# A change to a kernel

A Trainium2 kernel in raw Bass. Each change is traced through the code before it is run; then its result is given, and at the end why.

## The inputs

From the reference program:

~~~python
kernel_name = 'mk_gnn_resnorm_d2_gnn_r32_7b82ed'
~~~

The reference program's inputs, by name, type and shape:

~~~text
x: float32 [3125, 64]
src: int32 [100000]
dst: int32 [100000]
edge_attr_64: float32 [100000, 64]
edge_attr_9: float32 [100000, 9]
L0_gnn_u: float32 [64, 64]
L0_gnn_W1: float32 [192, 64]
L0_gnn_b1: float32 [64]
L0_gnn_W2: float32 [64, 64]
L0_gnn_b2: float32 [64]
L1_gnn_Wq: float32 [64, 128]
L1_gnn_Cqk: float32 [64, 9, 128]
L1_gnn_Cv: float32 [64, 9, 128]
L1_gnn_k_w1: float32 [64, 64]
L1_gnn_k_b1: float32 [64]
L1_gnn_k_w2: float32 [64, 128]
L1_gnn_k_b2: float32 [128]
L1_gnn_v_w1: float32 [64, 64]
L1_gnn_v_b1: float32 [64]
L1_gnn_v_w2: float32 [64, 128]
L1_gnn_v_b2: float32 [128]
L1_gnn_W_out: float32 [128, 64]
L1_gnn_W_self: float32 [64, 64]
L1_gnn_gamma: float32 [64]
L1_gnn_beta: float32 [64]
~~~

## The kernel

This version passes the check below. Parts that the changes do not touch are left out, as marked.

~~~python
from contextlib import ExitStack
import concourse.bass as bass
from concourse import mybir
ALU = mybir.AluOpType
ACT = mybir.ActivationFunctionType
AX_X = mybir.AxisListType.X
F32 = mybir.dt.float32
BF16 = mybir.dt.bfloat16
F32R = mybir.dt.float32r
I32 = mybir.dt.int32
P = 128
N = 3125
D = 64
NT = (N + P) // P
NP = NT * P
E = 100000
G = 512
NG = -(-E // G)
EP = NG * G
NK = EP // P
S = 9
SP3 = 3 * S
NJ = 5
CK, CV, NW = 0, NJ, 2 * NJ
H = 8
DH = 16
O = H * DH
RW = O + H
W = 2048
# ... lines 30 to 37 stand in the diff
SORT2 = 12
FAR = 3.0e38
EPS = 1e-5
def gnn_two_layers(nc, a, out):
    ctx = ExitStack()
    with ctx:
        def sb(name, shape, dt=F32):
            return ctx.enter_context(nc.sbuf_tensor(name, shape, dt))
        def sem(name):
            return ctx.enter_context(nc.semaphore(name))
        def dram(name, shape, dt=F32):
            return nc.dram_tensor(name, shape, dt, kind="Internal").ap()
        keep_d = dram("keep_d", [EP], BF16)
        reset_d = dram("reset_d", [EP], BF16)
        sh3_d = dram("sh3_d", [3, S, EP], BF16)
        aggrow_d = dram("aggrow_d", [EP, D])
        xtab_d = dram("xtab_d", [NP, 2 * D])
        qtab_d = dram("qtab_d", [NP, O])
        nrow_d = dram("nrow_d", [EP, RW])
        rows_s = dram("rows_s", [EP, RSW])
# ... lines 58 to 63 stand in the diff
        upper = sb("upper", [P, P])
        lower = sb("lower", [P, P])
        ones = sb("ones", [P, P])
        sel_f = sb("sel_f", [SP3, NJ * P])
        sel = sb("sel", [SP3, NJ, P], BF16)
# ... lines 69 to 76 left out
        w1u = sb("w1u", [D, D])
        b1 = sb("b1", [D, 1])
        u0 = sb("u0", [D, 1])
# ... lines 80 to 83 left out
        wself = sb("wself", [D, D])
        gamma = sb("gamma", [D, 1])
# ... lines 86 to 91 stand in the diff
        xa_t = sb("xa_t", [P, NP])
        h_t = sb("h_t", [D, NP])
# ... lines 94 to 99 stand in the diff
        so_lo, so_bc, so_prod = (free[:, i * P:(i + 1) * P] for i in range(3))
        so_hi = free[:, 3 * P:3 * P + NT]
# ... lines 102 to 105 left out
        so_pos = sb("so_pos", [P, 1], I32)
        bad_col = sb("bad_col", [P, 1])
        bad = sb("bad", [1, 1], I32)
# ... lines 109 to 111 left out
        b1e = sb("b1e", [D, 1])
        epst = sb("epst", [P, 1])
        bnc = sb("bnc", [D, 8])
        early_ctx = ExitStack()
        def early(name, shape, dt=F32):
            return early_ctx.enter_context(nc.sbuf_tensor(name, shape, dt))
        d_prev = early("d_prev", [P, NK], I32)
# ... lines 119 to 135 stand in the diff
        shf = early("shf", [S * SC, SW])
        shp = early("shp", [S * SC, SW], BF16)
        ea_all = early("ea_all", [P, 2 * W])
        ea_c = ea_all[0:D, :].rearrange("d (b w) -> d b w", b=2)
        q_r = ea_all[:, 0:NT * O].rearrange("p (t o) -> p t o", t=NT)
        keep_c = early("keep_c", [D, 2, W], BF16)
        run_c = early("run_c", [D, 2, W])
# ... lines 143 to 170 left out
        bank = [ctx.enter_context(nc.psum_tensor(f"bank{i}", [P, G], F32)) for i in range(8)]
# ... lines 172 to 185 left out
        so3_ps = sem("so3_ps")
        so3 = sem("so3")
# ... lines 188 to 194 stand in the diff
        sh_in = sem("sh_in")
        x_in = sem("x_in")
        flags_done = sem("flags_done")
        flags_out = sem("flags_out")
        split_done = sem("split_done")
        split_step = sem("split_step")
# ... lines 201 to 210 stand in the diff
        chunk_ps = sem("chunk_ps")
        chunk_row = sem("chunk_row")
# ... lines 213 to 215 left out
        b1e_ps = sem("b1e_ps")
        b1e_ok = sem("b1e_ok")
# ... lines 218 to 275 left out
        zeroed = sem("zeroed")
# ... lines 277 to 283 left out
        bn_sqrt = sem("bn_sqrt")
        y_ps = sem("y_ps")
# ... lines 286 to 293 stand in the diff
                   (wt[0:D, CV + 4, :], a["c_v"][8 * D:9 * D, :]), (wt[D:P, CV + 4, :], a["c_v"][8 * D:9 * D, :]),
                   (w1kv[:, 0:D], a["k_w1"]), (w1kv[:, D:P], a["v_w1"]),
                   (w2kv[0:D, :], a["k_w2"]), (w2kv[D:P, :], a["v_w2"]),
                   (b1kv[0:D, :], a["k_b1"]), (b1kv[D:P, :], a["v_b1"]), (b2k, a["k_b2"]), (b2v, a["v_b2"]),
                   (w1, a["w1"][0:P, :]), (w1u, a["w1"][P:P + D, :]), (b1, a["b1"]), (u0, a["u0"]),
                   (w2, a["w2"]), (b2, a["b2"]), (wq, a["wq"]), (wout, a["wout"]), (wself, a["wself"]),
                   (gamma, a["gamma"]), (beta, a["beta"])]
        ALL_WEIGHTS = 16 * len(WEIGHTS)
        def live(g):
            return not isinstance(g, int) or 0 <= g < NG
# ... lines 304 to 314 left out
        def carry(ins, s, n):
            return ins.wait_op(s, n, "sem-ge")
        def arrived(eng, ring, g, b, per=16):
            n = len(ring)
            if isinstance(g, int):
# ... lines 320 to 322 left out
        def loads_and_stores(sp, edges_t):
            sp.dma_start(x_r[:, :, 0:D], a["x"].rearrange("(t p) d -> p t d", p=P)).then_inc(x_in, 16)
# ... lines 325 to 330 stand in the diff
                if not isinstance(c, int) or c >= 2:
                    sp.wait_ge(chunk_run, c - 1)
                sp.dma_start(ea_c[:, b, :], edges_t[:, bass.ds(lo, W)]).then_inc(chunk_in[b], 16)
                sp.dma_start(keep_c[:, b, :],
                             keep_d[bass.ds(lo, W)].rearrange("(o w) -> o w", o=1).to_broadcast([D, W])
                             ).then_inc(chunk_in[b], 16)
            def store_chunk(c, b):
                sp.wait_ge(chunk_row, c * 2 + 2)
                sp.dma_start(aggrow_d[bass.ds(c * W, W), :].rearrange("(p j) d -> p (j d)", p=P),
# ... lines 340 to 351 left out
            for half in range(2):
                sp.dma_start(xtab_d[:, half * D:(half + 1) * D].rearrange("(t p) d -> p t d", p=P),
                             x1_r[:, :, :]).then_inc(tab_out, 16)
# ... lines 355 to 357 left out
            for part in range(3):
                sp.wait_ge(split_out[part], 16)
            def load_rs(g, b):
                used(sp, mx_ok, g)
                used(sp, dmr_ok, g)
                sp.dma_start(rs[:, b, :], reset_d[bass.ds(g * G, G)].rearrange("(o w) -> o w", o=1)
                             .to_broadcast([P, G])).then_inc(rs_in[b], 16)
            def load_edge(g, b):
                used(sp, shb_ps, g, NJ)
                used(sp, hid_ps, g)
                sp.dma_start(ea[:, b, :], edges_t[:, bass.ds(g * G, G)]).then_inc(ea_in[b], 16)
# ... lines 369 to 383 left out
        def _(sp):
            sp.dma_start(d_prev[:, :], a["dst_lin"][0:EP].rearrange("(p c) -> p c", p=P)).then_inc(dlin_in, 16)
# ... lines 386 to 393 stand in the diff
                with sp.Fori(0, NK) as k:
                    sp.dma_start(so_row[:, 0:D], a["ea_rows"][bass.ds(k * P, P), :]).then_inc(so_row_in, 16)
                    sp.dma_start(so_row[:, D:D + S], a["sh_rows"][bass.ds(k * P, P), :]).then_inc(so_row_in, 16)
                    for col, name in ((RS_SRC, "src_col"), (RS_DST, "dst_col")):
                        sp.dma_start(so_row[:, col:col + 1].bitcast(I32), a[name][bass.ds(k * P, P), :]
                                     ).then_inc(so_row_in, 16)
                    sp.wait_ge(so_placed, k * 16 + 16)
                    carry(sp.nop(nofuse=True), bad_ok, 1)
                with sp.Fori(0, NK) as k:
                    sp.dma_start(so_row, rows_s[bass.ds(k * P, P), :]).then_inc(so3_in, 16)
                    sp.wait_ge(so3, k * 3 + 3)
                    carry(sp.nop(nofuse=True), bad_ok, 1)
                    sp.dma_start(ea_s[:, bass.ds(k * P, P)], so_turn[0:D, :]).then_inc(so3_out, 16)
                    sp.dma_start(sh_s[:, bass.ds(k * P, P)], so_turn[D:D + S, :]).then_inc(so3_out, 16)
                    sp.dma_start(dst_s[bass.ds(k * P + 1, P)].rearrange("(p o) -> p o", o=1),
                                 so_row[:, RS_DST:RS_DST + 1].bitcast(I32)).then_inc(so3_out, 16)
# ... lines 410 to 413 left out
                sp.dma_start(d_prev[:, :], dst_s[0:EP].rearrange("(p c) -> p c", p=P)).then_inc(resorted, 16)
                sp.dma_start(d_this[:, :], dst_s[1:EP + 1].rearrange("(p c) -> p c", p=P)).then_inc(resorted, 16)
# ... lines 416 to 421 left out
            sp.dma_start(out.rearrange("(t p) d -> p t d", p=P), r_r[:, :, :]).then_inc(stored, 16)
            sp.wait_ge(stored, 16)
        @block.gpsimd
# ... lines 425 to 430 stand in the diff
            with pool.If(unsorted == 1):
                with pool.Fori(0, NK) as k:
                    pool.wait_ge(so2, k * SORT2 + (SORT2 - 1))
                    pool.wait_ge(so_row_in, k * 64 + 64)
# ... lines 435 to 440 stand in the diff
            for t in range(NT):
                pool.indirect_dma_start(x_r[:, t, D:2 * D], None, aggrow_d[:, :],
                                        bass.IndirectOffsetOnAxis(ap=end_i[:, t:t + 1], axis=0)).then_inc(agg_in, 16)
            pool.wait_ge(tab_out, 48)
            for part in range(3):
                pool.wait_ge(split_out[part], 16)
            for scanned in (mx, num, den):
                pool.memset(scanned[:, 1, G - 1:G], 0.0).then_inc(zeroed, 1)
            pool.wait_ge(tabs_in, 32)
            def gather(g, b, rows, ring, table, index, picked, picks, read):
                if not isinstance(g, int) or g >= 4:
                    arrived(pool, ring, g - 4, b, 64)
                pool.tensor_copy(picked[:, b, :], index[:, bass.ds(g * 4, 4)]).then_inc(picks, 1)
# ... lines 454 to 466 left out
            def shift(g, b):
                pool.wait_ge(mx_ok, g + 1)
                used(pool, den_ok, g)
                pool.tensor_tensor(dm[:, b, 1:G], mx[:, b, 0:G - 1], mx[:, b, 1:G], ALU.subtract).then_inc(dm_ok, 1)
# ... lines 471 to 474 left out
                pool.tensor_tensor(dm[:, b, :], dm[:, b, :], rs[:, b, :], ALU.add).then_inc(dmr_ok, 1)
# ... lines 476 to 488 left out
            for t in range(NT):
                pool.indirect_dma_start(end_rows[:, t, :], None, nrow_d[:, :],
                                        bass.IndirectOffsetOnAxis(ap=end_i[:, t:t + 1], axis=0)).then_inc(nrow_in, 16)
# ... lines 492 to 497 stand in the diff
            act.wait_ge(sh_in, 16)
            for part in range(3):
                if part > 0:
                    act.wait_ge(split_step, part)
                    act.wait_ge(split_out[part - 1], 16)
                act.activation(shp[:, :], shf[:, :], ACT.Copy).then_inc(split_done, 1)
                act.wait_ge(split_done, part + 1)
                act.dma_start(sh3_d[part].rearrange("s (c w) -> (s c) w", c=SC), shp[:, :]
                              ).then_inc(split_out[part], 16)
# ... lines 507 to 522 left out
            act.wait_ge(b1e_ok, 1)
# ... lines 524 to 569 left out
            def rows(g, b, h):
# ... lines 571 to 578 left out
            def body(t, b, q):
# ... lines 580 to 593 left out
                if live(t - 2):
                    rows(t - 2, b, 1)
# ... lines 596 to 598 left out
            for n, (lo, w) in enumerate(NODE_BLOCKS):
# ... lines 600 to 602 left out
            act.activation(bnc[:, 3:4], bnc[:, 2:3], ACT.Sqrt, scale=1.0 / N, bias=epst[0:D, :]).then_inc(bn_sqrt, 1)
            act.wait_ge(ln, LN_STEPS + 5)
# ... lines 605 to 615 stand in the diff
                    pe.wait_ge(so1, k * 3 + 2)
                    pe.matmul(bank[0][0:NT, 0:P], so_hi, so_lo, start=True, stop=True).then_inc(so1_ps, 1)
                pe.wait_ge(so_off, 2)
                pe.matmul(bank[0][0:NT, 0:1], upper[0:NT, 0:NT], so_cum[:, P - 1:P], start=True, stop=True
                          ).then_inc(so_off_ps, 1)
                pe.wait_ge(so_off, 5)
                with pe.Fori(0, NK) as k:
                    pe.wait_ge(so2, k * SORT2 + 4)
                    pe.transpose(bank[0][0:NT, 0:P], so_hi, ident[:, :])
                    pe.transpose(bank[1][:, 0:P], so_bc, ident[:, :]).then_inc(so2_turned, 1)
                    pe.wait_ge(so2, k * SORT2 + 5)
                    pe.matmul(bank[2][:, 0:P], so_hit, so_cum, start=True, stop=True)
                    pe.matmul(bank[3][0:NT, 0:P], so_hi, so_lo, start=True, stop=True).then_inc(so2_ps, 1)
# ... lines 629 to 640 stand in the diff
                    used(pe, chunk_row, c, 2)
                    for j in range(8):
# ... lines 643 to 667 stand in the diff
                for t in range(lo // P, (lo + w) // P):
                    tr = pe.transpose(bank[n][:, t * P - lo:(t + 1) * P - lo], x_r[:, t, :], ident[:, :])
                tr.then_inc(xat_ps, 1)
            for n, (lo, w) in enumerate(NODE_BLOCKS):
                pe.wait_ge(xat_ok, n + 1)
                pe.matmul(bank[n][0:D, 0:w], w1[:, :], xa_t[:, lo:lo + w], start=True, stop=True).then_inc(h1_ps, 1)
            for n, (lo, w) in enumerate(NODE_BLOCKS):
# ... lines 675 to 677 left out
            for b, tiles in ROW_TILES:
                for j, t in enumerate(tiles):
                    tr = pe.transpose(bank[b][:, j * D:(j + 1) * D], h_t[:, t * P:(t + 1) * P], ident[0:D, 0:D])
                tr.then_inc(rr_ps, 1)
            pe.wait_ge(x1_ok, 1)
            for n, (lo, w) in enumerate(NODE_BLOCKS):
                for t in range(lo // P, (lo + w) // P):
                    tr = pe.transpose(bank[n][0:D, t * P - lo:(t + 1) * P - lo], x1_r[:, t, :], ident[:, :])
                tr.then_inc(x1t_ps, 1)
            for n, (lo, w) in enumerate(NODE_BLOCKS):
                pe.wait_ge(x1t_ok, n + 1)
                for t in range(lo // P, (lo + w) // P):
                    mm = pe.matmul(bank[n][:, t * P - lo:(t + 1) * P - lo], x1_t[:, t * P:(t + 1) * P], wq[:, :],
                                   start=True, stop=True)
                mm.then_inc(q_ps, 1)
# ... lines 693 to 695 left out
            def x_turn(g, q):
# ... lines 697 to 700 left out
                for k in range(4):
                    tr = pe.transpose(ps_xw[:, k * P:(k + 1) * P], xg[:, q, k, :], ident[:, :])
                tr.then_inc(xt_ps, 1)
# ... lines 704 to 708 left out
            def q_turn(g, q):
# ... lines 710 to 714 left out
                for k in range(4):
                    tr = pe.transpose(ps_qa[:, k * P:(k + 1) * P], qg[:, q, k, :], ident[:, :])
                tr.then_inc(qt_ps, 1)
# ... lines 718 to 750 left out
            def scores(g, b):
                pe.wait_ge(kq_ok, g + 1)
                pe.wait_ge(qt_ok, g + 3 if not isinstance(g, int) or g + 3 <= NG else NG)
                pe.matmul(ps_qa[:, :], headones[:, :], kq[:, b, :], start=True, stop=True).then_inc(att_ps, 1)
            def row_turn(g, b, h):
# ... lines 756 to 759 left out
                for i in range(2):
                    j = 2 * h + i
                    pe.transpose(ps_r[:, i * O:(i + 1) * O], num[:, b, bass.ds(j, P, 4)], ident[:, :])
                    mm = pe.matmul(ps_r[:, 2 * O + i * H:2 * O + (i + 1) * H], den[:, b, bass.ds(j, P, 4)],
                                   ident[:, bass.ds(0, H, DH)], start=True, stop=True)
                mm.then_inc(row_ps, 1)
# ... lines 766 to 792 left out
            for n, (lo, w) in enumerate(NODE_BLOCKS):
                for t in range(lo // P, (lo + w) // P):
                    tr = pe.transpose(bank[n][:, t * P - lo:(t + 1) * P - lo], end_rows[:, t, 0:O], ident[:, :])
                tr.then_inc(upd_ps, 1)
            for n, (lo, w) in enumerate(NODE_BLOCKS):
# ... lines 798 to 801 left out
            for b, tiles in ROW_TILES:
                for j, t in enumerate(tiles):
                    tr = pe.transpose(bank[b][:, j * D:(j + 1) * D], h_t[:, t * P:(t + 1) * P], ident[0:D, 0:D])
# ... lines 805 to 818 stand in the diff
            dve.wait_ge(bad_step, 1)
            dve.tensor_reduce(bad_col[:, :], falls, AX_X, ALU.add).then_inc(bad_step, 1)
# ... lines 821 to 830 stand in the diff
                    dve.tensor_scalar(so_lo, iota_row[:, :], lo_f[:, bass.ds(k, 1)], None, ALU.is_equal
                                      ).then_inc(so1, 1)
                    dve.tensor_scalar(so_hi, iota_row[:, 0:NT], hi_f[:, bass.ds(k, 1)], None, ALU.is_equal
                                      ).then_inc(so1, 1)
                    dve.wait_ge(so1_ps, k + 1)
                    dve.tensor_tensor(so_count, so_count, bank[0][0:NT, 0:P], ALU.add).then_inc(so1, 1)
                    dve.wait_ge(so1, k * 3 + 3)
                dve.tensor_tensor_scan(so_cum, ones[0:NT, :], so_count, 0.0, ALU.mult, ALU.add).then_inc(so_off, 1)
# ... lines 839 to 841 left out
                dve.tensor_tensor(so_cum, so_cum, so_count, ALU.subtract).then_inc(so_off, 1)
                dve.wait_ge(so_off, 4)
                dve.tensor_scalar(so_cum, so_cum, so_before, None, ALU.add).then_inc(so_off, 1)
                dve.wait_ge(so_off, 5)
                with dve.Fori(0, NK) as k:
# ... lines 847 to 850 left out
                    dve.tensor_copy(so_dst, dst_t[:, bass.ds(k, 1)]).then_inc(so2, 1)
                    dve.wait_ge(so2, k * SORT2 + 3)
                    dve.tensor_scalar(so_bc, ones[:, :], so_dst, None, ALU.mult).then_inc(so2, 1)
                    dve.wait_ge(so2_turned, k + 1)
                    dve.tensor_copy(so_hit, bank[0][0:NT, 0:P]).then_inc(so2, 1)
                    dve.scalar_tensor_tensor(out=so_bc, in0=bank[1][:, 0:P], scalar=so_dst, in1=lower[:, :],
                                             op0=ALU.is_equal, op1=ALU.mult).then_inc(so2, 1)
                    dve.wait_ge(so2, k * SORT2 + 6)
                    dve.tensor_reduce(so_rank, so_bc, AX_X, ALU.add).then_inc(so2, 1)
                    dve.wait_ge(so2_ps, k + 1)
                    dve.tensor_tensor(so_prod, bank[2][:, 0:P], so_lo, ALU.mult).then_inc(so2, 1)
                    dve.wait_ge(so2, k * SORT2 + 8)
                    dve.tensor_reduce(so_base, so_prod, AX_X, ALU.add).then_inc(so2, 1)
                    dve.wait_ge(so2, k * SORT2 + 9)
                    dve.tensor_tensor(so_posf, so_base, so_rank, ALU.add).then_inc(so2, 1)
                    dve.wait_ge(so2, k * SORT2 + 10)
                    dve.tensor_copy(so_pos[:, :], so_posf).then_inc(so2, 1)
                    dve.tensor_tensor(so_cum, so_cum, bank[3][0:NT, 0:P], ALU.add).then_inc(so2, 1)
                    dve.wait_ge(so2, k * SORT2 + SORT2)
                    dve.wait_ge(so_placed, k * 16 + 16)
                with dve.Fori(0, NK) as k:
                    dve.wait_ge(so3_ps, k + 1)
                    dve.tensor_copy(so_turn, bank[0][0:D + S, 0:P]).then_inc(so3, 1)
                    dve.tensor_copy(src_t[:, bass.ds(k, 1)], so_row[:, RS_SRC:RS_SRC + 1].bitcast(I32)
                                    ).then_inc(so3, 1)
                    dve.tensor_copy(dst_t[:, bass.ds(k, 1)], so_row[:, RS_DST:RS_DST + 1].bitcast(I32)
# ... lines 877 to 894 stand in the diff
                    dve.wait_ge(chunk_run, c)
                if not isinstance(c, int) or c >= 2:
# ... lines 897 to 937 stand in the diff
            dve.tensor_tensor(x_r[:, :, D:2 * D], x_r[:, :, D:2 * D],
                              has[:, :].rearrange("p (t o) -> p t o", o=1).to_broadcast([P, NT, D]), ALU.mult
                              ).then_inc(masked, 1)
            dve.wait_ge(b1e_ok, 1)
            for n, (lo, w) in enumerate(NODE_BLOCKS):
                dve.wait_ge(h1_sig, n + 1)
                dve.scalar_tensor_tensor(out=h_t[:, lo:lo + w], in0=bank[n][0:D, 0:w], scalar=b1e[:, :],
                                         in1=sg_t[:, lo:lo + w], op0=ALU.add, op1=ALU.mult).then_inc(h1_ok, 1)
            for n, (lo, w) in enumerate(NODE_BLOCKS):
                dve.wait_ge(h2_sig, n + 1)
                dve.scalar_tensor_tensor(out=h_t[:, lo:lo + w], in0=bank[n][0:D, 0:w], scalar=b2[:, :],
                                         in1=sg_t[:, lo:lo + w], op0=ALU.add, op1=ALU.mult).then_inc(h2_ok, 1)
# ... lines 950 to 959 left out
            def layer_norm(dst, ok, base):
                dve.tensor_reduce(mean[:, :], r_r[:, :, :], AX_X, ALU.add).then_inc(ln, 1)
                dve.wait_ge(ln, base + 1)
                dve.tensor_scalar(mean[:, :], mean[:, :], 1.0 / D, None, ALU.mult).then_inc(ln, 1)
                dve.wait_ge(ln, base + 2)
                dve.tensor_tensor(r_r[:, :, :], r_r[:, :, :], spread_cols(mean), ALU.subtract).then_inc(ln, 1)
                dve.wait_ge(ln, base + 3)
                dve.tensor_tensor(sq_r, r_r[:, :, :], r_r[:, :, :], ALU.mult).then_inc(ln, 1)
                dve.wait_ge(ln, base + 4)
                dve.tensor_reduce(var[:, :], sq_r, AX_X, ALU.add).then_inc(ln, 1)
                dve.wait_ge(ln_sqrt, base // LN_STEPS + 1)
                dve.reciprocal(rstd[:, :], rstd[:, :]).then_inc(ln, 1)
                dve.wait_ge(ln, base + LN_STEPS)
# ... lines 973 to 979 stand in the diff
                    dve.wait_ge(xt_ok, g + 1)
                    used(dve, acc_ps, g)
                dve.tensor_tensor(z[:, j, :], bank[2 + (NJ * b + j) % 2][:, :], xt[:, b, :], ALU.mult
                                  ).then_inc(z_ok, 1)
            def outer_low(g, b, j):
                dve.wait_ge(zh_ok, g * NJ + (j + 1))
                rows = slice(0, P) if j < 4 else slice(D, P)
                low = z_l[:, b, j, :] if j < 4 else z_h[rows, b, j, :]
                dve.tensor_tensor(low, z[rows, j, :], z_h[rows, b, j, :].bitcast(F32), ALU.subtract
                                  ).then_inc(zl_ok, 1)
            def key_query(g, b):
# ... lines 991 to 993 left out
                dve.scalar_tensor_tensor(out=qt[:, b, :], in0=ps_xw[:, :], scalar=b2k[:, :], in1=qt[:, b, :],
                                         op0=ALU.add, op1=ALU.mult).then_inc(wkq_ok, 1)
            def weigh(g, b):
# ... lines 997 to 999 left out
                dve.tensor_tensor(kq[:, b, :], ps_k[:, :], qt[:, b, :], ALU.mult).then_inc(kq_ok, 1)
                dve.wait_ge(wv_ok, g + 1)
                dve.tensor_tensor(val[:, b, :], ps_v[:, :], wv[:, b, :], ALU.mult).then_inc(val_ok, 1)
            def maxima(g, b):
# ... lines 1004 to 1008 left out
                dve.tensor_tensor_scan(mx[:, b, :], rs[:, b, :], ps_qa[:, :], mx[:, 1 - b, G - 1:G],
                                       ALU.add, ALU.max).then_inc(mx_ok, 1)
            def below(g, b):
                dve.wait_ge(mx_ok, g + 1)
                used(dve, ex_ok, g)
                dve.tensor_tensor(ex[:, b, :], ps_qa[:, :], mx[:, b, :], ALU.subtract).then_inc(am_ok, 1)
            def weigh_values(g, b):
                dve.wait_ge(ex_ok, g + 1)
                dve.wait_ge(val_ok, g + 1)
                dve.tensor_tensor(val[:, b, :], val[:, b, :], ex[:, b, :], ALU.mult).then_inc(ev_ok, 1)
            def sum_values(g, b):
# ... lines 1020 to 1024 left out
                dve.tensor_tensor_scan(num[:, b, :], dm[:, b, :], val[:, b, :], num[:, 1 - b, G - 1:G],
                                       ALU.mult, ALU.add).then_inc(num_ok, 1)
            def sum_exponents(g, b):
                if not isinstance(g, int) or g >= 1:
                    dve.wait_ge(den_ok, g)
                dve.tensor_tensor_scan(den[:, b, :], dm[:, b, :], ex[:, b, :], den[:, 1 - b, G - 1:G],
                                       ALU.mult, ALU.add).then_inc(den_ok, 1)
# ... lines 1032 to 1067 left out
            dve.tensor_scalar(rden[:, :, :], end_rows[:, :, O:RW], 1e-16, None, ALU.add).then_inc(upd_step, 1)
# ... lines 1069 to 1072 left out
            dve.tensor_tensor(heads, heads, rden[:, :, :].rearrange("p t (h o) -> p t h o", o=1)
                              .to_broadcast([P, NT, H, DH]), ALU.mult).then_inc(upd_step, 1)
# ... lines 1075 to 1078 left out
            dve.tensor_reduce(bnc[:, 0:1], h_t[:, 0:N], AX_X, ALU.add).then_inc(bn, 1)
            dve.wait_ge(bn, 1)
            dve.tensor_scalar(bnc[:, 1:2], bnc[:, 0:1], 1.0 / N, None, ALU.mult).then_inc(bn, 1)
            dve.wait_ge(bn, 2)
            dve.tensor_scalar(h_t[:, :], h_t[:, :], bnc[:, 1:2], None, ALU.subtract).then_inc(bn, 1)
            dve.wait_ge(bn, 3)
            dve.tensor_tensor(sg_t[:, :], h_t[:, :], h_t[:, :], ALU.mult).then_inc(bn, 1)
            dve.wait_ge(bn, 4)
            dve.tensor_reduce(bnc[:, 2:3], sg_t[:, 0:N], AX_X, ALU.add).then_inc(bn, 1)
# ... lines 1088 to 1090 left out
            dve.tensor_tensor(bnc[:, 5:6], bnc[:, 4:5], gamma[:, :], ALU.mult).then_inc(bn, 1)
            dve.wait_ge(bn, 7)
            dve.tensor_scalar(h_t[:, :], h_t[:, :], bnc[:, 5:6], beta[:, :], ALU.mult, ALU.add).then_inc(bn, 1)
            for b, tiles in ROW_TILES:
                dve.wait_ge(y_ps, b + 1)
                dve.tensor_tensor(r_r[:, tiles[0]:tiles[-1] + 1, :],
                                  bank[b][:, 0:len(tiles) * D].rearrange("p (t d) -> p t d", d=D),
                                  x1_r[:, tiles[0]:tiles[-1] + 1, :], ALU.add).then_inc(rr_ok, 1)
            dve.wait_ge(rr_ok, 2 * len(ROW_TILES))
            layer_norm(r_r[:, :, :], out_ok, LN_STEPS)
def kernel(**inputs):
# ... lines 1102 to 1108 left out
    src = _np.pad(v["src"], (0, pad))
    dst = _np.pad(v["dst"], (0, pad), constant_values=N)
# ... lines 1111 to 1115 left out
    arrays = {
# ... lines 1117 to 1125 left out
        "w1": v["L0_gnn_W1"], "b1": v["L0_gnn_b1"][:, None], "u0": v["L0_gnn_u"][0][:, None],
        "w2": v["L0_gnn_W2"], "b2": v["L0_gnn_b2"][:, None],
        "wq": l1("Wq"), "wout": l1("W_out"), "wself": l1("W_self"),
        "gamma": l1("gamma")[:, None], "beta": l1("beta")[:, None],
# ... lines 1130 to 1135 stand in the diff
    nc = _bacc.Bacc("TRN2", target_bir_lowering=False, num_devices=1)
    feed, aps = {}, {}
    for name, x in arrays.items():
        x = _np.ascontiguousarray(x)
        feed[f"in_{name}"] = x
        aps[name] = nc.dram_tensor(f"in_{name}", x.shape, _mybir.dt.from_np(x.dtype), kind="ExternalInput").ap()
# ... lines 1142 to 1145 left out
~~~

## The check

Each version is built for the chip and then run in the instruction-level simulator with its race detector on. The run must end, and the outputs must be finite and agree with the reference within bounds. A version can fail by a data race, a semaphore race, a deadlock, NaN or inf, wrong values, a read of memory that it has not written, or a refusal by the build. The simulator fills memory that was never written with NaN and refuses most reads of bytes that still belong to an earlier tile.

## Change 1, to the kernel above

~~~diff
--- before.py
+++ after.py
@@ -30,8 +30,8 @@
 NC = EP // W
 WJ = W // P
 NODE_BLOCKS = [(b, min(G, NP - b)) for b in range(0, NP, G)]
-OH = 8
-NOH = NK // OH
+RP = 7
+RL = NK // RP
 LN_STEPS = 6
 RS_SRC, RS_DST = D + S, D + S + 1
 RSW = D + S + 2
@@ -58,6 +58,7 @@
         ea_s = dram("ea_s", [D, EP])
         sh_s = dram("sh_s", [S, EP])
         dst_s = dram("dst_s", [EP + 1], I32)
+        dst_d = dram("dst_d", [EP], I32)
         ident = sb("ident", [P, P])
         headones = sb("headones", [P, O])
         iota_row = sb("iota_row", [P, P])
@@ -86,6 +87,7 @@
         beta = sb("beta", [D, 1])
         src_t = sb("src_t", [P, NK], I32)
         dst_t = sb("dst_t", [P, NK], I32)
+        node_i = sb("node_i", [P, NT], I32)
         has = sb("has", [P, NT])
         end_i = sb("end_i", [P, NT], I32)
         x_r = sb("x_r", [P, NT, 2 * D])
@@ -94,6 +96,7 @@
         r_r = sb("r_r", [P, NT, D])
         x1_r = sb("x1_r", [P, NT, D])
         x1_t = sb("x1_t", [D, NP])
+        flags = [v[:, :, :].rearrange("p t d -> p (t d)").bitcast(BF16) for v in (r_r, x1_r)]
         sq_r = x_r[:, :, 0:D]
         sg_t = x_r[0:D, :, :].rearrange("p t d -> p (t d)")
         free = x_r[:, :, :].rearrange("p t o -> p (t o)")
@@ -119,17 +122,23 @@
         d_this = early("d_this", [P, NK], I32)
         keep = early("keep", [P, NK], BF16)
         reset = early("reset", [P, NK], BF16)
-        lo_i = early("lo_i", [P, NK], I32)
-        hi_i = early("hi_i", [P, NK], I32)
-        lo_f = early("lo_f", [P, NK])
-        hi_f = early("hi_f", [P, NK])
-        oh_lo = early("oh_lo", [P, 2, OH, P], BF16)
-        oh_hi = early("oh_hi", [P, 2, OH, NT], BF16)
+        first_f = early("first_f", [P, RP])
+        tile_f = early("tile_f", [P, NT])
+        rel_f = early("rel_f", [P, RP, NT])
+        row_f = early("row_f", [P, NT])
+        row_i = early("row_i", [P, NT], I32)
+        within = early("within", [P, NT])
+        end_f = early("end_f", [P, NT])
+        one_col = early("one_col", [P, 2 * NT - 1], BF16)
         count = early("count", [NT, P])
-        cum = early("cum", [NT, P])
-        before = early("before", [NT, 1])
-        count_t = early("count_t", [P, NT])
-        end_f = early("end_f", [P, NT])
+        with ExitStack() as sort_ctx:
+            def sorting(name, dt):
+                return sort_ctx.enter_context(nc.sbuf_tensor(name, [P, NK], dt))
+            lo_i = sorting("lo_i", I32)
+            hi_i = sorting("hi_i", I32)
+            lo_f = sorting("lo_f", F32)
+            hi_f = sorting("hi_f", F32)
+        dst_rows = early("dst_rows", [P, NT, RL], I32)
         wt = early("wt", [P, NW, O])
         SC = 14
         SW = EP // SC
@@ -188,7 +197,7 @@
         so3_out = sem("so3_out")
         so_first = sem("so_first")
         resorted = sem("resorted")
-        hilo2 = sem("hilo2")
+        consts_in = sem("consts_in")
         loaded = sem("loaded")
         dlin_in = sem("dlin_in")
         tabs_in = sem("tabs_in")
@@ -201,10 +210,11 @@
         split_out = [sem(f"split_out{i}") for i in range(3)]
         sel_done = sem("sel_done")
         hilo = sem("hilo")
-        onehot = sem("onehot")
-        counted = sem("counted")
-        hist_ps = sem("hist_ps")
-        hist_ok = sem("hist_ok")
+        find_step = sem("find_step")
+        below_ok = sem("below_ok")
+        below_ps = sem("below_ps")
+        dst_out = sem("dst_out")
+        dst_rows_in = sem("dst_rows_in")
         ends_ok = sem("ends_ok")
         chunk_in = [sem(f"chunk_in{i}") for i in range(2)]
         chunk_run = sem("chunk_run")
@@ -286,8 +296,10 @@
         out_ok = sem("out_ok")
         stored = sem("stored")
         block = ctx.enter_context(nc.Block())
-        WEIGHTS = [(ident, a["ident"]), (headones, a["headones"]),
-                   (iota_row, a["iota_row"]), (upper, a["upper"]), (lower, a["lower"]), (sel_f, a["sel"]),
+        CONSTS = [(iota_row, a["iota_row"]), (ident, a["ident"]), (upper, a["upper"]), (lower, a["lower"]),
+                  (node_i, a["node_id"])]
+        ALL_CONSTS = 16 * len(CONSTS)
+        WEIGHTS = [(sel_f, a["sel"]), (headones, a["headones"]),
                    (wt[:, CK:CK + 4, :], a["c_k"][0:8 * D, :].rearrange("(j p) o -> p j o", p=P)),
                    (wt[:, CV:CV + 4, :], a["c_v"][0:8 * D, :].rearrange("(j p) o -> p j o", p=P)),
                    (wt[0:D, CK + 4, :], a["c_k"][8 * D:9 * D, :]), (wt[D:P, CK + 4, :], a["c_k"][8 * D:9 * D, :]),
@@ -325,6 +337,7 @@
             sp.wait_ge(flags_done, 2)
             sp.dma_start(keep_d.rearrange("(p c) -> p c", p=P), keep[:, :]).then_inc(flags_out, 16)
             sp.dma_start(reset_d.rearrange("(p c) -> p c", p=P), reset[:, :]).then_inc(flags_out, 16)
+            sp.dma_start(dst_d.rearrange("(p c) -> p c", p=P), d_this[:, :]).then_inc(dst_out, 16)
             sp.wait_ge(flags_out, 32)
             def load_chunk(c, b):
                 lo = c * W
@@ -386,8 +399,8 @@
             sp.dma_start(d_this[:, :], a["dst_lin"][1:EP + 1].rearrange("(p c) -> p c", p=P)).then_inc(dlin_in, 16)
             sp.dma_start(dst_t[:, :], a["dst_t"]).then_inc(tabs_in, 16)
             sp.dma_start(src_t[:, :], a["src_t"]).then_inc(tabs_in, 16)
-            for dst, src in WEIGHTS:
-                sp.dma_start(dst[:] if not isinstance(dst, bass.AP) else dst, src).then_inc(loaded, 16)
+            for dst, src in CONSTS:
+                sp.dma_start(dst[:, :], src).then_inc(consts_in, 16)
             sp.wait_ge(bad_ok, 1)
             unsorted = sp.value_load(bad[0:1, 0:1], min_val=0, max_val=1)
             with sp.If(unsorted == 1):
@@ -425,6 +438,9 @@
         def _(pool):
             pool.memset(ones[:, :], 1.0).then_inc(zeroed, 1)
             pool.memset(epst[:, :], EPS).then_inc(zeroed, 1)
+            pool.memset(one_col[:, :], 0.0).then_inc(zeroed, 1)
+            pool.wait_ge(zeroed, 3)
+            pool.memset(one_col[:, NT - 1:NT], 1.0).then_inc(zeroed, 1)
             pool.memset(run_c[:, 1, W - 1:W], 0.0).then_inc(zeroed, 1)
             pool.wait_ge(bad_ok, 1)
             unsorted = pool.value_load(bad[0:1, 0:1], min_val=0, max_val=1)
@@ -435,6 +451,12 @@
                     carry(pool.indirect_dma_start(rows_s[:, :], bass.IndirectOffsetOnAxis(ap=so_pos[:, 0:1], axis=0),
                                                   so_row, None), bad_ok, 1).then_inc(so_placed, 16)
                 pool.wait_ge(so3, 3 * NK)
+            pool.wait_ge(find_step, 6)
+            pool.wait_ge(dst_out, 16)
+            for t in range(NT):
+                pool.indirect_dma_start(dst_rows[:, t, :], None, dst_d.rearrange("(r c) -> r c", c=RL),
+                                        bass.IndirectOffsetOnAxis(ap=row_i[:, t:t + 1], axis=0)
+                                        ).then_inc(dst_rows_in, 16)
             pool.wait_ge(ends_ok, 2)
             pool.wait_ge(chunk_out[0], 16 * ((NC + 1) // 2))
             pool.wait_ge(chunk_out[1], 16 * (NC // 2))
@@ -492,6 +514,8 @@
         ROW_TILES = [(b, list(range(8 * b, min(8 * b + 8, NT)))) for b in range(-(-NT // 8))]
         @block.scalar
         def _(act):
+            for dst, src in WEIGHTS:
+                act.dma_start(dst[:] if not isinstance(dst, bass.AP) else dst, src).then_inc(loaded, 16)
             act.wait_ge(loaded, ALL_WEIGHTS)
             act.activation(sel[:, :, :].rearrange("k j m -> k (j m)"), sel_f[:, :], ACT.Copy).then_inc(sel_done, 1)
             act.activation(wt_h[:, :, :], wt[:, :, :], ACT.Copy).then_inc(wth_ok, 1)
@@ -605,11 +629,11 @@
             act.activation(rstd[:, :], var[:, :], ACT.Sqrt, scale=1.0 / D, bias=epst[:, :]).then_inc(ln_sqrt, 1)
         @block.tensor
         def _(pe):
-            pe.wait_ge(loaded, ALL_WEIGHTS)
             pe.wait_ge(zeroed, 1)
             pe.wait_ge(bad_step, 2)
             pe.matmul(bank[6][0:1, 0:1], bad_col[:, :], ones[:, 0:1], start=True, stop=True).then_inc(bad_ps, 1)
             pe.wait_ge(bad_ok, 1)
+            pe.wait_ge(consts_in, ALL_CONSTS)
             unsorted = pe.value_load(bad[0:1, 0:1], min_val=0, max_val=1)
             with pe.If(unsorted == 1):
                 with pe.Fori(0, NK) as k:
@@ -629,12 +653,19 @@
                 with pe.Fori(0, NK) as k:
                     pe.wait_ge(so3_in, k * 16 + 16)
                     pe.transpose(bank[0][0:D + S, 0:P], so_row[:, 0:D + S], ident[:, :]).then_inc(so3_ps, 1)
-            def count_tiles(n, b, first=False, last=False):
-                pe.wait_ge(onehot, n * 2 + 2)
-                for k in range(OH):
-                    mm = pe.matmul(bank[7][0:NT, 0:P], oh_hi[:, b, k, :], oh_lo[:, b, k, :],
-                                   start=first and k == 0, stop=last and k == OH - 1)
-                mm.then_inc(counted, 1)
+            pe.wait_ge(zeroed, 4)
+            pe.wait_ge(below_ok, 1)
+            for k in range(RP):
+                pe.wait_ge(below_ok, k + 1)
+                for t in range(NT):
+                    mm = pe.matmul(bank[7][0:NT, 0:P], one_col[:, NT - 1 - t:2 * NT - 1 - t],
+                                   flags[k % 2][:, t * P:(t + 1) * P],
+                                   start=k == 0 and t == 0, stop=k == RP - 1 and t == NT - 1)
+                mm.then_inc(below_ps, 1)
+            pe.wait_ge(find_step, 4)
+            pe.transpose(bank[7][:, P:P + NT], count[:, :], ident[0:NT, 0:NT]).then_inc(below_ps, 1)
+            pe.wait_ge(loaded, ALL_WEIGHTS)
+            pe.matmul(bank[6][0:D, 448:449], w1u[:, :], u0[:, :], start=True, stop=True).then_inc(b1e_ps, 1)
             def chunk_rows(c, b):
                 pe.wait_ge(chunk_run, c + 1)
                 for h in range(2):
@@ -643,25 +674,14 @@
                         tr = pe.transpose(bank[2 * b + h][:, j * D:(j + 1) * D],
                                           run_c[:, b, bass.ds(8 * h + j, P, WJ)], ident[0:D, 0:D])
                         if j == 0:
-                            carry(tr, loaded, ALL_WEIGHTS)
+                            carry(tr, consts_in, ALL_CONSTS)
                     tr.then_inc(chunk_ps, 1)
-            def chunk(c, b, first=False, last=False):
-                count_tiles(c * 2, 0, first=first)
-                count_tiles(c * 2 + 1, 1, last=last)
-                chunk_rows(c, b)
-            chunk(0, 0, first=True)
-            chunk(1, 1)
+            chunk_rows(0, 0)
+            chunk_rows(1, 1)
             with pe.Fori(0, (NC - 3) // 2) as i:
                 for r in range(2):
-                    chunk(i * 2 + (2 + r), r)
-            chunk(NC - 1, 0, last=True)
-            pe.wait_ge(hist_ok, 2)
-            pe.matmul(bank[7][0:D, 448:449], w1u[:, :], u0[:, :], start=True, stop=True).then_inc(b1e_ps, 1)
-            pe.matmul(bank[7][0:NT, 256:257], upper[0:NT, 0:NT], cum[:, P - 1:P], start=True, stop=True
-                      ).then_inc(hist_ps, 1)
-            pe.wait_ge(hist_ok, 4)
-            pe.transpose(bank[7][:, 320:320 + NT], cum[:, :], ident[0:NT, 0:NT])
-            pe.transpose(bank[7][:, 352:352 + NT], count[:, :], ident[0:NT, 0:NT]).then_inc(hist_ps, 1)
+                    chunk_rows(i * 2 + (2 + r), r)
+            chunk_rows(NC - 1, 0)
             pe.wait_ge(masked, 1)
             pe.wait_ge(chunk_row, 2 * NC)
             for n, (lo, w) in enumerate(NODE_BLOCKS):
@@ -805,14 +825,6 @@
                 tr.then_inc(y_ps, 1)
         @block.vector
         def _(dve):
-            def halves(step):
-                dve.tensor_scalar(lo_i[:, :], dst_t[:, :], P - 1, None, ALU.bitwise_and).then_inc(step, 1)
-                dve.tensor_scalar(hi_i[:, :], dst_t[:, :], 7, None, ALU.logical_shift_right).then_inc(step, 1)
-                dve.wait_ge(step, 2)
-                dve.tensor_copy(lo_f[:, :], lo_i[:, :]).then_inc(step, 1)
-                dve.tensor_copy(hi_f[:, :], hi_i[:, :]).then_inc(step, 1)
-            dve.wait_ge(tabs_in, 32)
-            halves(hilo)
             dve.wait_ge(dlin_in, 32)
             falls = x1_r[:, :, :].rearrange("p t d -> p (t d)")[:, 0:NK]
             dve.tensor_tensor(falls, d_this[:, :], d_prev[:, :], ALU.is_lt).then_inc(bad_step, 1)
@@ -821,10 +833,16 @@
             dve.wait_ge(bad_ps, 1)
             dve.tensor_scalar(bad[:, :], bank[6][0:1, 0:1], 1.0, None, ALU.min).then_inc(bad_ok, 1)
             dve.wait_ge(bad_ok, 1)
-            dve.wait_ge(hilo, 4)
-            dve.wait_ge(loaded, ALL_WEIGHTS)
+            dve.wait_ge(consts_in, ALL_CONSTS)
+            dve.wait_ge(tabs_in, 32)
             unsorted = dve.value_load(bad[0:1, 0:1], min_val=0, max_val=1)
             with dve.If(unsorted == 1):
+                dve.tensor_scalar(lo_i[:, :], dst_t[:, :], P - 1, None, ALU.bitwise_and).then_inc(hilo, 1)
+                dve.tensor_scalar(hi_i[:, :], dst_t[:, :], 7, None, ALU.logical_shift_right).then_inc(hilo, 1)
+                dve.wait_ge(hilo, 2)
+                dve.tensor_copy(lo_f[:, :], lo_i[:, :]).then_inc(hilo, 1)
+                dve.tensor_copy(hi_f[:, :], hi_i[:, :]).then_inc(hilo, 1)
+                dve.wait_ge(hilo, 4)
                 dve.memset(so_count, 0.0).then_inc(so_off, 1)
                 dve.wait_ge(so_off, 1)
                 with dve.Fori(0, NK) as k:
@@ -877,18 +895,40 @@
                                     ).then_inc(so3, 1)
                     dve.wait_ge(so3_out, k * 48 + 48)
                 dve.wait_ge(so3, 3 * NK)
-                halves(hilo2)
-                dve.wait_ge(hilo2, 4)
                 dve.wait_ge(resorted, 32)
             dve.tensor_tensor(keep[:, :], d_prev[:, :], d_this[:, :], ALU.is_equal).then_inc(flags_done, 1)
             dve.wait_ge(flags_done, 1)
             dve.tensor_scalar(reset[:, :], keep[:, :], -1.0, FAR, ALU.add, ALU.mult).then_inc(flags_done, 1)
+            def across(v, n, axis):
+                if axis == 1:
+                    return v.rearrange("p (k o) -> p k o", o=1).to_broadcast([P, v.shape[1], n])
+                return v.rearrange("p (o k) -> p o k", o=1).to_broadcast([P, n, v.shape[1]])
+            dve.tensor_copy(first_f[:, :], d_this[:, bass.ds(0, RP, RL)]).then_inc(find_step, 1)
+            dve.tensor_scalar(tile_f[:, :], iota_row[:, 0:NT], float(P), None, ALU.mult).then_inc(find_step, 1)
+            dve.wait_ge(find_step, 2)
+            dve.tensor_tensor(rel_f[:, :, :], across(first_f[:, :], NT, 1), across(tile_f[:, :], RP, 2), ALU.subtract
+                              ).then_inc(find_step, 1)
+            dve.wait_ge(find_step, 3)
+            for k in range(RP):
+                if k >= 2:
+                    dve.wait_ge(below_ps, k - 1)
+                dve.tensor_tensor(flags[k % 2].rearrange("p (t m) -> p t m", t=NT),
+                                  across(rel_f[:, k, :], P, 1), across(iota_row[:, :], NT, 2), ALU.is_le
+                                  ).then_inc(below_ok, 1)
             dve.wait_ge(wth_ok, 1)
             dve.tensor_tensor(wt_l[:, :, :], wt[:, :, :], wt_h[:, :, :].bitcast(F32), ALU.subtract).then_inc(wtl_ok, 1)
-            for part in range(2):
+            dve.wait_ge(b1e_ps, 1)
+            dve.tensor_tensor(b1e[:, :], bank[6][0:D, 448:449], b1[:, :], ALU.add).then_inc(b1e_ok, 1)
+            dve.wait_ge(below_ps, RP)
+            dve.tensor_copy(count[:, :], bank[7][0:NT, 0:P]).then_inc(find_step, 1)
+            dve.wait_ge(below_ps, RP + 1)
+            dve.tensor_scalar(row_f[:, :], bank[7][:, P:P + NT], -1.0, 0.0, ALU.add, ALU.max).then_inc(find_step, 1)
+            dve.wait_ge(find_step, 5)
+            dve.tensor_copy(row_i[:, :], row_f[:, :]).then_inc(find_step, 1)
+            def sh_remainder(part):
                 dve.wait_ge(split_done, part + 1)
                 dve.tensor_tensor(shf[:, :], shf[:, :], shp[:, :], ALU.subtract).then_inc(split_step, 1)
-            dve.wait_ge(zeroed, 3)
+            dve.wait_ge(zeroed, 5)
             def run(c, b):
                 arrived(dve, chunk_in, c, b, 32)
                 if not isinstance(c, int) or c >= 1:
@@ -897,41 +937,33 @@
                     dve.wait_ge(chunk_ps, c * 2 - 2)
                 dve.tensor_tensor_scan(run_c[:, b, :], keep_c[:, b, :], ea_c[:, b, :], run_c[:, 1 - b, W - 1:W],
                                        ALU.mult, ALU.add).then_inc(chunk_run, 1)
-            def one_hots(n, b):
-                if not isinstance(n, int) or n >= 2:
-                    dve.wait_ge(counted, n - 1)
-                for f, oh, width in ((lo_f, oh_lo, P), (hi_f, oh_hi, NT)):
-                    dve.tensor_tensor(oh[:, b, :, :],
-                                      f[:, bass.ds(n * OH, OH)].rearrange("p (k o) -> p k o", o=1)
-                                      .to_broadcast([P, OH, width]),
-                                      iota_row[:, 0:width].rearrange("p (o w) -> p o w", o=1)
-                                      .to_broadcast([P, OH, width]),
-                                      ALU.is_equal).then_inc(onehot, 1)
-            def chunk(c, b):
-                run(c, b)
-                one_hots(c * 2, 0)
-                one_hots(c * 2 + 1, 1)
-            chunk(0, 0)
-            chunk(1, 1)
-            with dve.Fori(0, (NC - 3) // 2) as i:
+            run(0, 0)
+            sh_remainder(0)
+            run(1, 1)
+            sh_remainder(1)
+            with dve.Fori(0, 8) as i:
                 for r in range(2):
-                    chunk(i * 2 + (2 + r), r)
-            chunk(NC - 1, 0)
-            dve.wait_ge(counted, NOH)
-            dve.tensor_copy(count[:, :], bank[7][0:NT, 0:P]).then_inc(hist_ok, 1)
-            dve.wait_ge(hist_ok, 1)
-            dve.tensor_tensor_scan(cum[:, :], ones[0:NT, :], count[:, :], 0.0, ALU.mult, ALU.add).then_inc(hist_ok, 1)
-            dve.wait_ge(hist_ps, 1)
-            dve.tensor_copy(before[:, :], bank[7][0:NT, 256:257]).then_inc(hist_ok, 1)
-            dve.wait_ge(hist_ok, 3)
-            dve.tensor_scalar(cum[:, :], cum[:, :], before[:, :], None, ALU.add).then_inc(hist_ok, 1)
-            dve.wait_ge(hist_ps, 2)
-            dve.tensor_scalar(end_f[:, :], bank[7][:, 320:320 + NT], -1.0, 0.0, ALU.add, ALU.max).then_inc(hist_ok, 1)
-            dve.tensor_scalar(has[:, :], bank[7][:, 352:352 + NT], 0.0, None, ALU.is_gt).then_inc(ends_ok, 1)
-            dve.wait_ge(hist_ok, 5)
+                    run(i * 2 + (2 + r), r)
+            dve.wait_ge(dst_rows_in, 16 * NT)
+            for slot, op in enumerate((ALU.is_le, ALU.is_equal)):
+                dve.tensor_tensor(flags[slot][:, 0:NT * RL].rearrange("p (t c) -> p t c", t=NT), dst_rows[:, :, :],
+                                  across(node_i[:, :], RL, 1), op).then_inc(find_step, 1)
+            dve.wait_ge(find_step, 8)
+            rows = [flags[slot][:, 0:NT * RL].rearrange("p (t c) -> p t c", t=NT) for slot in range(2)]
+            dve.tensor_reduce(within[:, :], rows[0], AX_X, ALU.add).then_inc(find_step, 1)
+            dve.tensor_reduce(has[:, :], rows[1], AX_X, ALU.max).then_inc(ends_ok, 1)
+            dve.wait_ge(find_step, 9)
+            dve.tensor_scalar(end_f[:, :], row_f[:, :], float(RL), -1.0, ALU.mult, ALU.add).then_inc(find_step, 1)
+            dve.wait_ge(find_step, 10)
+            dve.tensor_tensor(end_f[:, :], end_f[:, :], within[:, :], ALU.add).then_inc(find_step, 1)
+            dve.wait_ge(find_step, 11)
+            dve.tensor_scalar(end_f[:, :], end_f[:, :], 0.0, None, ALU.max).then_inc(find_step, 1)
+            dve.wait_ge(find_step, 12)
             dve.tensor_copy(end_i[:, :], end_f[:, :]).then_inc(ends_ok, 1)
-            dve.wait_ge(b1e_ps, 1)
-            dve.tensor_tensor(b1e[:, :], bank[7][0:D, 448:449], b1[:, :], ALU.add).then_inc(b1e_ok, 1)
+            with dve.Fori(8, (NC - 3) // 2) as i:
+                for r in range(2):
+                    run(i * 2 + (2 + r), r)
+            run(NC - 1, 0)
             dve.wait_ge(agg_in, 16 * NT)
             dve.wait_ge(x_in, 16)
             dve.wait_ge(ends_ok, 2)
@@ -973,7 +1005,7 @@
                 dve.tensor_tensor(dst, r_r[:, :, :], spread_cols(rstd), ALU.mult).then_inc(ok, 1)
             dve.wait_ge(rr_ok, len(ROW_TILES))
             layer_norm(x1_r[:, :, :], x1_ok, 0)
-            dve.wait_ge(zeroed, 6)
+            dve.wait_ge(zeroed, 8)
             def outer(g, b, j):
                 dve.wait_ge(shb_ps, g * NJ + (j + 1))
                 if j == 0:
@@ -1130,6 +1162,7 @@
         "ident": (k == m).astype(_np.float32),
         "headones": (k // DH == m // DH).astype(_np.float32),
         "iota_row": (m + 0 * k).astype(_np.float32),
+        "node_id": (k + P * _np.arange(NT)[None, :]).astype(_np.int32),
         "upper": (k < m).astype(_np.float32), "lower": (m < k).astype(_np.float32),
         "sel": (s27 == _np.minimum(2 * (col // P) + col % P // D, S - 1)).astype(_np.float32),
     }
~~~

### Trace

1. Hunks in order.
- Constants: `OH`, `NOH` go; `RP = 7`, `RL = NK // RP = 112` arrive.
- DRAM `dst_d` [EP] I32 and SBUF `node_i` [P, 25] I32 are added.
- `flags` are two BF16 views of `r_r` and `x1_r`, 3200 elements each per partition.
- Early tiles: one-hot and `cum` tiles go; `first_f`, `tile_f`, `rel_f`, `row_f`, `row_i`, `within`, `one_col` arrive. `lo_i`, `hi_i`, `lo_f`, `hi_f` sit in a context that closes before `dst_rows` is allocated.
- Semaphores: `consts_in`, `find_step`, `below_ok`, `below_ps`, `dst_out`, `dst_rows_in` replace `hilo2`, `onehot`, `counted`, `hist_ps`, `hist_ok`.
- The load list is split: CONSTS on SP, WEIGHTS on ACT.
- SP stores `d_this` to `dst_d` and issues CONSTS.
- Pool: `one_col` memsets, and 25 indirect gathers into `dst_rows`.
- PE: a counting loop into bank 7, a transpose of `count`, then the `b1e_ps` matmul into bank 6; the chunk loop keeps only its transposes.
- DVE: `halves` moves into the If; a search by row firsts; `b1e` moved early; `run` loops split at i = 8; `zeroed` thresholds 5 and 8.
- Host: `node_id`.

2. Sizes. NT = 25, NP = 3200, EP = 100352, NK = 784, NC = 49. Each partition of `d_this` holds 784 = 7 × 112 edges, so `dst_d` seen as rows of 112 has 896 rows. A flags slot needs NT × P = 3200 BF16, exactly 1600 fp32 of `r_r`. The later use needs 25 × 112 = 2800, which fits. Does SBUF grow? The freed four tiles are 12544 bytes and `dst_rows` takes 11200 of that; the removed 4096 + 800 + 512 + 104 bytes exceed the small additions of about 1.3 KB. It shrinks.

3. Does `dst_rows` over `lo_i` and the others race? Their writes and reads lie in the DVE If. The gathers wait `pool.wait_ge(find_step, 6)`, and increment 6 is `row_i`'s copy, after that branch on DVE. In the sorted case the tiles are untouched. Closed by that wait.

4. `zeroed` counts: ones 1, epst 2, `one_col` zeros 3, `one_col` centre 4, `run_c` 5, three more 8. The centre memset follows `pool.wait_ge(zeroed, 3)`, so the overwrite is ordered. PE waits 4, DVE 5 and 8. The counts agree.

5. Constants. CONSTS has five DMAs, 80 in all. DVE waits 80 before reading `iota_row` or `node_i`; PE waits 80 before the first transpose with `ident`. PE's first matmul reads `bad_col` and `ones` only, covered by `bad_step` 2 and `zeroed` 1. WEIGHTS waits on ACT and PE use the full count, as the Trainium skill's page "DMA: Bandwidth & Descriptors" requires. `wt` on DVE comes after `wth_ok`, which ACT raises after `loaded`. No unloaded read here.

6. Operands of the search. `bass.ds(0, RP, RL)` takes columns 0, 112, …, 672. `rel_f` is [P, 7, 25] from broadcasts of matching shape. For each k the flags view is [P, 25, 128] and holds `first - 128t <= m`. The slice `one_col[:, 24 - t:49 - t]` puts its single 1 at column t: t = 0 gives 24:49 with the 1 first; t = 24 gives 0:25 with the 1 last. Thus row t of bank 7 gains block t's count. One start, at k = 0 and t = 0, opens the group and nothing else writes the bank before it stops. The values and flags are sound.

7. Slot reuse of `flags`. k = 0 and 1 write slots 0 and 1. k = 2 waits `below_ps` ≥ 1, which is PE's last read of slot 0; k = 6 waits 5, the end of k = 4 on the same slot. Slot 1 over `falls`: `falls` was last read by the reduce of `bad_step` 2, which PE awaited before `bad_ps`, and DVE waited on that. Closed.

8. After the counting loop PE executes, in order:
`pe.wait_ge(find_step, 4)`
`pe.transpose(bank[7][:, P:P + NT], count...).then_inc(below_ps, 1)`
`pe.wait_ge(loaded, ALL_WEIGHTS)`
`pe.matmul(bank[6][0:D, 448:449], w1u...).then_inc(b1e_ps, 1)`.
Who brings `find_step` to 4? DVE's increments in order: `first_f` 1, `tile_f` 2, `rel_f` 3, then `tensor_copy(count[:, :], bank[7]...)` 4.

9. What does DVE wait on between 3 and 4? The k loop ends with a wait for `below_ps` ≥ 5, which PE meets. Then `dve.wait_ge(wth_ok, 1)`, which ACT meets from the weight loads. Then `wt_l`. Then `dve.wait_ge(b1e_ps, 1)`, the `b1e` add, `dve.wait_ge(below_ps, RP)`, and only then the `count` copy.
So DVE stands at `b1e_ps` ≥ 1 with `find_step` = 3. PE finishes k = 6, `below_ps` = 7, and stands at `find_step` ≥ 4. The matmul that raises `b1e_ps` is two waits further down PE's stream; the copy that raises `find_step` is further down DVE's stream.

10. Can anything else break the cycle? The old `b1e_ps` matmul, after `hist_ok` 2, is removed, and PE's stream from the counting loop through the matmul is printed unbroken. Even another increment placed after it could not run, since PE is in order and held. `find_step` has increments only on DVE, and no other engine's changed lines raise it; Pool only waits for 6. ACT's next need from DVE is `split_step`, issued after the block; its line `act.wait_ge(b1e_ok, 1)` needs DVE too. SP waits for `chunk_run` at c = 2. Every engine stops, on any schedule and in both the sorted and unsorted branches.

11. Does an earlier fault come first? Bank 6: `bad` reads it before `bad_ok`, PE writes again only after. Bank 7: DVE has not read it by the stall. `dst_d` is written by SP from `d_this`, whose last write precedes `flags_done`. In the sorted case no race appears before the stall. `tensor_tensor` BF16 outputs go to SBUF, and BF16 matmul operands start on element boundaries, which the SBUF page accepts.

12. The remaining part, briefly. `row_f` = count − 1 clamped to 0, at most 895, inside 896 rows. `end = row × 112 − 1 + within` is the last edge not above the node. `find_step` then runs 7 and 8 for compares, 9 `within`, 10 to 12 for `end_f`. The run loops cover 2–17, 18–47 and 48. These are consistent but never reached.

13. Weighing: the fault found is the DVE–PE circular wait, `b1e_ps` ≥ 1 against `find_step` ≥ 4, and it is certain on every schedule. The forecast is a deadlock right after the seventh counting pass, before any output is stored.

Verdict before the run: it deadlocks (chance of passing: 2 in 100).

### Result

The version deadlocked.

~~~text
DeadlockException: Deadlock detected!
simulate(): machine quiescent with 15 timeline(s) still parked — deadlock:
  Core 0: DVE waits for PE, PE waits for DVE.
  The program has branches, so an instruction said to be still to come may never run.
  Core 0: DVE is stuck at I-4100 (TensorTensor, kernel.py:921): b1e_ps (Sem148) is 0 and must be >= 1. PE I-2505 (Matmult, kernel.py:668) would add 1, but comes 1 instruction after I-2503, where PE is stuck.
  Core 0: PE is stuck at I-2503 (Matmult, kernel.py:666): find_step (Sem133) is 3 and must be >= 4. DVE I-4102 (TensorCopy, kernel.py:923) would add 1, but comes 1 instruction after I-4100, where DVE is stuck; 8 more instructions would add to it.
  Core 0: PL is stuck at I-764 (EventSemaphore, just before kernel.py:457): find_step (Sem133) is 3 and must be >= 6. DVE I-4102 (TensorCopy, kernel.py:923) would add 1, but comes 1 instruct
~~~

## Trying a fix

Steps 8 to 10 found this fault. DVE at I-4100 reads b1e_ps 0 and needs 1; PE at I-2503 reads find_step 3 and needs 4. PE must raise b1e_ps before that wait, which also keeps the early `b1e` add. The message is cut at Pool.

~~~diff
--- before.py
+++ after.py
@@ -663,8 +663,8 @@
                                    start=k == 0 and t == 0, stop=k == RP - 1 and t == NT - 1)
                 mm.then_inc(below_ps, 1)
+            pe.wait_ge(loaded, ALL_WEIGHTS)
+            pe.matmul(bank[6][0:D, 448:449], w1u[:, :], u0[:, :], start=True, stop=True).then_inc(b1e_ps, 1)
             pe.wait_ge(find_step, 4)
             pe.transpose(bank[7][:, P:P + NT], count[:, :], ident[0:NT, 0:NT]).then_inc(below_ps, 1)
-            pe.wait_ge(loaded, ALL_WEIGHTS)
-            pe.matmul(bank[6][0:D, 448:449], w1u[:, :], u0[:, :], start=True, stop=True).then_inc(b1e_ps, 1)
             def chunk_rows(c, b):
                 pe.wait_ge(chunk_run, c + 1)
~~~

The matmul needs only the weight loads and the finished read of `bad` in bank 6, so `b1e_ps` reaches 1, DVE copies `count`, and `find_step` reaches 4. No count or space total changes, and `b1` is covered through PE's wait for `loaded`. The remaining risk is a fault in the code that was never reached: the gathers into `dst_rows`, the reuse of `flags`, the split `run` loops, or reused early memory behind left-out lines. Chance of passing: 82 in 100.

The patched version passed the check.

The run confirms that the stall is gone and that the code behind it passes the check; the patched version was not run on a chip. The patch cures the fault and keeps the early `b1e` add. The `count` transpose now also follows the `loaded` wait, but DVE's `wth_ok` wait already put `count` behind it. "PE must raise b1e_ps" is too strong: moving DVE's wait and add below the `row_i` copy would also serve.

## Why change 1 failed

The rule is that a wait cannot be met by an increment lying behind a wait that depends on it. It follows from the in-order streams in the code. Before the change DVE waited for `b1e_ps` only after the `end_i` copy, and the last wait in front of PE's matmul was for `hist_ok` 2, which DVE had raised earlier.

A chip would hang too (not run): the Trainium skill's "Debugging Trainium Hangs" lists an unsatisfiable set of semaphore waits as a cause, and its TensorE page keeps MATMULs in program order.

The trace in hindsight. The forecast was right. Steps 8 to 10 decided it: step 8 wrote out PE's order, step 9 set DVE's `b1e_ps` wait before the fourth `find_step` increment, and step 10 found no other source.

Step 9's "two waits further down PE's stream" holds only if the `find_step` wait at which PE already stands is counted; past it, only the `loaded` wait remains before the matmul.

The message confirms that this stall comes first. The pass of the patched version bears out, in the simulator and for the inputs used, the slot reuse in step 7 and the later arithmetic in step 12. It tests the overlay in step 3 only if the run took the unsorted branch, which the printed text does not show; the order of the waits in step 3 carries that point.

To carry over. When a change moves an instruction that raises or awaits a semaphore, write out the streams of the engines concerned and check that no awaited increment lies behind a wait that itself needs, directly or through other engines, the waiting engine to get past the point where it stands.
